# A change to a kernel

A Trainium2 kernel in raw Bass. Each change is traced through the code before it is run; then its result is given, and at the end why.

## The kernel

This version passes the check below. Parts that the changes do not touch are left out, as marked.

~~~python
from contextlib import ExitStack
import numpy as np
import concourse.bass as bass
import concourse.mybir as mybir
F32 = mybir.dt.float32
BF16 = mybir.dt.bfloat16
I32 = mybir.dt.int32
U32 = mybir.dt.uint32
ALU = mybir.AluOpType
ACT = mybir.ActivationFunctionType
AX = mybir.AxisListType
P = 128
NB, T, D = 16, 256, 128
NT = NB * T // P
H, DH = 16, 8
NP = H // 2
BLK = 64
NBLK = T // BLK
RANK = 8
LORA_SCALE = 16 / RANK
E, HID = 8, 512
VL = BLK
NC_H = HID // P
W2, NB1, CROW = HID, HID + NC_H * D, HID + NC_H * D + NC_H
WB = CROW + D
SLOT_TILES = (NB * T + E * (P - 1)) // P
ROW, ROW_TOKEN = D + 16, D
SLOT_ROWS = (SLOT_TILES + 3) // 4 * 4
ROWS_PER_P = SLOT_ROWS
EPS = 1e-5
LN_GROUPS = (slice(0, 4), slice(4, 8), slice(8, NT))
NEG = -1e30
PLACES_BOTH = ((2,), (5,), ())
PLACES_Q = ((0, 1), (3,), (4,))
PLACES_K = ((3, 4), (0,), (1,))
COPIES = [len(both) + len(q) + len(k) for both, q, k in zip(PLACES_BOTH, PLACES_Q, PLACES_K)]
PART_BUFS = 4
ROW_STEP = 8
CONST_SLOT, MAX_SLOT = 6, 7
FIRST_MAX, MAX_STEP = ROW_STEP + MAX_SLOT, 2 * ROW_STEP
MAX_PARTS = 4
HALF = 64
STACKS = 4
XT = ((0, 1), (1, 2)) + tuple((b, b + 2) for b in range(2, NB, 2))
NX = len(XT)
XT_OF = {b: m for m, (b0, b1) in enumerate(XT) for b in range(b0, b1)}
NORM_VEC, NORM_ACT = (0, 1), (2, 4, 5)
NORM_POOL = tuple(n for n in range(NT) if n not in NORM_VEC + NORM_ACT)
UNITS = ([(3, (p, p + 1)) for p in range(0, NP, 2)] + [(2, (p, p + 1)) for p in range(0, NP, 2)]
         + [(1, tuple(range(p, p + 4))) for p in (0, 4)] + [(0, tuple(range(NP)))])
NU = len(UNITS)
GROUPS = ((0, 1), (2, 3), (4, 5), (6, 7), (8, 9), (10,))
NG = len(GROUPS)
BURSTS = ((0, 1, 2, 3), (4, 5, 6, 7), (8, 9, 10))
NPV = len(BURSTS)
BURST_OF = {u: n for n, units in enumerate(BURSTS) for u in units}
BURST_AT = {2: (0, 0), 4: (0, 1), 0: (1, 2)}
PROBS = 8
AHEAD = 4
TURN_O, PROJECT, TURN_MAX, TURN_BACK, VALUES_OF, OUT = 1, 1, 2, 3, 3, 4
FIRST_SCATTER = NG + 2
FIRST_TILE = FIRST_SCATTER + NT + 3
TURNS = list(range(FIRST_TILE, FIRST_TILE + SLOT_TILES))
PLACES = [divmod(g, NG) for g in TURNS + [TURNS[-1] + 1]]
TILES_AT = {place: (t,) for t, place in enumerate(PLACES)}
SCATTER_AT = {divmod(FIRST_SCATTER + n, NG): n for n in range(NT)}
QUADS = (SLOT_TILES + 3) // 4
ROWS_PLACE = divmod(FIRST_TILE - 1, NG)
TURN_AT = {PLACES[max(4 * q - 2, 0)]: q for q in range(1, QUADS)} | {ROWS_PLACE: 0}
ROWS_AT = {PLACES[4 * q - 6]: q for q in range(2, QUADS)}
ZERO_CHUNKS = 5
CLEAR_AT = {(0, 0): 0, (0, 1): 1, (0, 2): 2, (0, 4): 3, (0, 5): 4}
EXPERT_AT = {(1 + e // 2, 4 + e % 2): e for e in range(E)}
K_ON_ACT = 2
CROW_AT = (5, 1)
CROW_SPREAD_AT = (5, 2)
XT_AT = {(0, g): (2 * g + 3, 2 * g + 4) for g in range((NX - 3) // 2)}
LOGITS_AT = {(0, g + 1): ms for (_, g), ms in XT_AT.items()}
CHOOSE_AT, COUNT_AT, RANK_AT = (0, 4), (0, 5), (1, 0)
CHUNK = 4
CHUNKS = NT // CHUNK
FIRST_LOAD = TURNS[-1] + 3
LOAD_AT = {divmod(FIRST_LOAD + c, NG): c for c in range(CHUNKS)}
GATE_AT = {divmod(FIRST_LOAD + 2 + c, NG): c for c in range(CHUNKS)}
PRODUCT_AT = {divmod(i * NG + g + 1, NG): c for (i, g), c in GATE_AT.items()}
GATED_AT = {max(divmod(i * NG + g + 1, NG), (2 * c + 3, 0)): c for (i, g), c in PRODUCT_AT.items() if c < CHUNKS - 1}
POOL_ADDS = 4
STORE_AT = {divmod(i * NG + g + 2, NG): c for (i, g), c in GATED_AT.items()}
def bank_uses():
    vec, act = [], []
# ... lines 91 to 104 left out
    for i in range(NB):
        for g, units in enumerate(GROUPS):
# ... lines 107 to 125 left out
                act.append(("counts",))
            if (i, g) == RANK_AT:
                vec.append(("rank",))
            if (i, g) == CROW_AT:
                vec.append(("crow",))
            if (i, g) == CROW_SPREAD_AT:
                vec += [("crow", 0), ("crow", 1)]
# ... lines 133 to 142 left out
VEC, ACTS = bank_uses()
def program(nc, x, w_dense, lora, br, b1, w_experts, const_f32, const_bf16, const_rows, zero_rows, out):
    x_tiles = x.rearrange("b (j p) d -> p (b j) d", p=P)
    out_tiles = out.rearrange("b (j p) d -> p (b j) d", p=P)
    xs_dram = nc.dram_tensor("sorted_rows", [SLOT_ROWS * P, ROW], F32).ap()
    y_dram = nc.dram_tensor("expert_rows", [(NT + SLOT_ROWS) * P, D], F32).ap()
    y_tiles = y_dram[0:NT * P].rearrange("(n p) d -> p n d", p=P)
    const_bf16, const_rows, zero_rows = (a.bitcast(BF16) for a in (const_bf16, const_rows, zero_rows))
    ctx = ExitStack()
    with ctx:
        def sb(name, shape, dt=F32):
            return ctx.enter_context(nc.sbuf_tensor(name, shape, dt))
        def sem(name):
            return ctx.enter_context(nc.semaphore(name))
        banks = [ctx.enter_context(nc.psum_tensor(f"bank{i}", [P, 512], F32)) for i in range(8)]
        vec_bank, act_bank, pv_bank = banks[0:4], banks[4:7], banks[7]
        cf = sb("cf", [P, 2 * P + 64 + NT + ROWS_PER_P])
        ident_f = cf[:, 0:P]
        ones_f = cf[:, P:2 * P]
        iota8 = cf[:, 2 * P:2 * P + 8]
        iota_tile = cf[0:1, 2 * P + 8:2 * P + 8 + SLOT_TILES]
        of_half = cf[:, 2 * P + 50:2 * P + 52]
        token_ids = cf[:, 2 * P + 64:2 * P + 64 + NT]
        spare_ids = cf[:, 2 * P + 64 + NT:]
        cb = sb("cb", [P, 2 * BLK + 2 * P + 2 * (NT + 1) * E + 2], BF16)
        mask_qk = cb[:, 0:BLK]
        mask_kq = cb[:, BLK:2 * BLK]
# ... lines 170 to 185 left out
        b1_cols = sb("b1_cols", [P, E, NC_H, E])
        zeros = sb("zeros", [P, D])
        x_all = sb("x_all", [P, NT, D])
        rows_all = sb("rows_all", [P, NT, ROW])
        xn_all = rows_all[:, :, 0:D]
        xnT_all = sb("xnT_all", [P, NB, T])
        s_all = xnT_all[:, :, :].rearrange("p b (j d) -> p (b j) d", d=D)
        stats = sb("stats", [P, NT, 6])
# ... lines 194 to 197 left out
        logits = sb("logits", [P, NT, E])
        onehot_b = sb("onehot_b", [P, NT, E], BF16)
        tile_counts = sb("tile_counts", [P, 2, P], BF16)
        r32 = sb("r32", [P, 4, NT])
        r8 = sb("r8", [P, 8, E])
        r8i = sb("r8i", [P, 2, E], I32)
        slot_of = sb("slot_of", [P, NT], U32)
        te_cmp = sb("te_cmp", [1, SLOT_TILES, E])
        te_f = sb("te_f", [1, 2, SLOT_TILES])
        tile_expert = sb("tile_expert", [1, SLOT_TILES], I32)
# ... lines 208 to 221 left out
        w_all = sb("w_all", [P, E, WB])
        w_slots = sb("w_slots", [P, 3, WB])
        w_slot = [w_slots[:, r] for r in range(3)]
        xs_slot = sb("xs_slot", [P, 2, 4, ROW])
        token_of = sb("token_of", [P, SLOT_ROWS], U32)
        xsT_slot = sb("xsT_slot", [P, 2, 4, P])
        crow_diag = hT[0:E, :, :, :].rearrange("p r c k -> p (r c k)").rearrange("p (e d) -> p e d", e=E)
        clear_src = w_all[:, :, :].rearrange("p e f -> p (e f)")[:, 0:ROWS_PER_P * ROW].rearrange("p (r d) -> p r d", d=ROW)
        rt = xs_slot[:, :, :, :].rearrange("p r j d -> p (r j d)")[:, 0:3 * NT * E].rearrange("p (c n) -> p c n", c=3)
        y_slot = sb("y_slot", [P, 3, D])
        y_tok = xn_all
        gate_e = [w_slot[r][:, 0:CHUNK * D].rearrange("p (j d) -> p j d", d=D) for r in range(2)]
        names = """x_in0 x_in1 x_in2 x_in3 x_in4 dense_in ident_in masks_in biases_in zero_src zero_rows_src zeros_out lora_ps w_eff_done experts_in
            var_done std_done nmr_done dve_seq xn_vec xn_pool xn_act lg_done part1_done part2_done part3_done
            q1_out0 q1_out1 q1_out2 q1_out3 q2_out0 q2_out1 q2_out2 q2_out3 q3_out0 q3_out1 q3_out2 q3_out3 nmax_zero max_zeroed0 max_zeroed1
            const_rows_in vd_zero vd_one onehot_done counts_done slots_done tile_expert_done scattered row_pads ids_done spare_src tokens_kept
            max_in0 max_in1 nmax1 nmax_r nmax2 nmax3
            v_half_done pv_ps oT_done rz_done b1_done b1_cols_done crow_diag_done
            w_done xs_in0 xs_in1 y_out0 y_out1 y_out2
            gathered0 gathered1 gathered2 gathered3 gathered4 gathered5 gathered6 gathered7 tanh_done gate_done gated_done
            added added_vec last_done stored""".split()
        S = {n: sem(n) for n in names}
        vec_full, vec_empty = ([sem(f"vec_{n}{k}") for k in range(4)] for n in ("full", "empty"))
        act_full, act_empty = ([sem(f"act_{n}{k}") for k in range(3)] for n in ("full", "empty"))
        def wait(eng, name, value):
            if value > 0:
                eng.wait_ge(S[name], value)
# ... lines 249 to 251 left out
        def wait_vec_full(eng, *key):
            k, use = VEC[key]
            eng.wait_ge(vec_full[k], use + 1)
            return vec_bank[k], vec_empty[k]
        def wait_act_full(eng, *key):
            k, use = ACTS[key]
            eng.wait_ge(act_full[k], use + 1)
            return act_bank[k], act_empty[k]
        def wait_vec_emptied(eng, *key):
            k, use = VEC[key]
            eng.wait_ge(vec_empty[k], use + 1)
        def wait_act_emptied(eng, *key):
            k, use = ACTS[key]
            eng.wait_ge(act_empty[k], use + 1)
        def store_q(eng, b, part):
            eng.wait_ge(S[f"part{part + 1}_done"], b + 1)
            for c in PLACES_Q[part]:
                eng.dma_start(q_all[c::ROW_STEP, b % STACKS], parts[:, b % PART_BUFS, part, 0]).then_inc(S[f"q{part + 1}_out{b % PART_BUFS}"], 16)
        def store_k(eng, b, part):
            eng.wait_ge(S[f"part{part + 1}_done"], b + 1)
            for c in PLACES_K[part]:
                eng.dma_start(k_all[c::ROW_STEP, b % STACKS], parts[:, b % PART_BUFS, part, 1]).then_inc(S[f"q{part + 1}_out{b % PART_BUFS}"], 16)
        block = ctx.enter_context(nc.Block())
        @block.sync
        def _(sp):
# ... lines 277 to 285 left out
            def clear_max_rows(b):
                wait_act_emptied(sp, "scores", b - STACKS, NU - 1)
                sp.dma_start(q_all[FIRST_MAX::MAX_STEP, b % STACKS], zero_rows.rearrange("x (p t) -> x p t", p=NP)).then_inc(S[f"max_zeroed{b % 2}"], 16)
            def store_both(b, part):
                sp.wait_ge(S[f"part{part + 1}_done"], b + 1)
                for c in PLACES_BOTH[part]:
                    sp.dma_start(qk_all[c::ROW_STEP, b % STACKS].rearrange("x p s t -> x p (s t)"),
                                 parts[:, b % PART_BUFS, part].rearrange("p s t -> p (s t)")).then_inc(S[f"q{part + 1}_out{b % PART_BUFS}"], 16)
            def load_max_rows(b):
                wait_act_emptied(sp, "nmax", b)
                sp.dma_start(q_all[FIRST_MAX::MAX_STEP, b % STACKS], nmaxT[b % 2][:, :]).then_inc(S[f"max_in{b % 2}"], 16)
            def clear_rows(c):
                if c == 0:
                    sp.wait_ge(S["zero_rows_src"], 1)
                rows = ROWS_PER_P // ZERO_CHUNKS
                sp.dma_start(xs_dram.rearrange("(p n r) d -> p n (r d)", p=P, n=ZERO_CHUNKS)[:, c],
                             clear_src[:, c * rows:(c + 1) * rows].rearrange("p r d -> p (r d)")).then_inc(S["zeros_out"], 16)
            for b in range(AHEAD):
                for part in range(3):
                    store_both(b, part)
# ... lines 306 to 308 left out
            load_max_rows(0)
            def load_expert(e):
                sp.dma_start(w_all[:, e, 0:NB1], w_experts[e]).then_inc(S["experts_in"], 16)
            def load_rows(q):
                tiles = min(4, SLOT_TILES - 4 * q)
                if q == 0:
                    sp.wait_ge(S["scattered"], 16 * NT)
                if q >= 2:
                    k, use = ACTS["rows", q - 2]
                    sp.wait_ge(act_full[k], use + 1)
                    sp.wait_ge(S["tokens_kept"], q - 1)
                sp.dma_start(xs_slot[:, q % 2, 0:tiles, :],
                             xs_dram[4 * q * P:(4 * q + tiles) * P].rearrange("(j p) d -> p j d", p=P)).then_inc(S[f"xs_in{q % 2}"], 16)
            def load_y(c):
                if c == 0:
                    for r in range(3):
                        sp.wait_ge(S[f"y_out{r}"], 16 * (SLOT_TILES // 3))
                tiles = slice(CHUNK * c, CHUNK * (c + 1))
                sp.dma_start(y_tok[:, tiles, :], y_tiles[:, tiles, :]).then_inc(S[f"gathered{c}"], 16)
# ... lines 328 to 334 left out
            for i in range(NB):
                for g in range(NG):
# ... lines 337 to 346 left out
                        if i > 0 and i + 3 < NB:
                            store_q(sp, i + 3, 2)
                            store_k(sp, i + 3, 2)
                    if (i, g) in CLEAR_AT:
                        clear_rows(CLEAR_AT[i, g])
                    if (i, g) in EXPERT_AT:
                        if EXPERT_AT[i, g] == 0:
                            sp.wait_ge(S["zeros_out"], 16 * ZERO_CHUNKS)
                        load_expert(EXPERT_AT[i, g])
                    if (i, g) == ROWS_PLACE:
                        load_rows(0)
                        load_rows(1)
                    if (i, g) in ROWS_AT:
                        load_rows(ROWS_AT[i, g])
                    if (i, g) in LOAD_AT:
                        load_y(LOAD_AT[i, g])
                    if (i, g) in STORE_AT:
# ... lines 364 to 373 left out
        def _(pool):
            pool.memset(zeros[:, :], 0.0).then_inc(S["zero_src"], 1)
            for r in range(2):
                pool.memset(v_diag[r][:, :, :, :], 0.0).then_inc(S["vd_zero"], 1)
            for r in range(2):
                pool.memset(nmax[r][:, :, :, :], 0.0).then_inc(S["nmax_zero"], 1)
            pool.memset(rows_all[:, :, D:], 0.0).then_inc(S["row_pads"], 1)
            pool.wait_ge(S["vd_zero"], 2)
            pool.wait_ge(S["ident_in"], 16)
            for r in range(2):
                pool.tensor_copy(v_halves[r][:, :, :, DH], of_half.unsqueeze(1).to_broadcast([P, NBLK * NP, 2])).then_inc(S["vd_one"], 1)
            pool.wait_ge(S["row_pads"], 1)
            pool.tensor_copy(rows_all[:, :, ROW_TOKEN].bitcast(U32), token_ids).then_inc(S["ids_done"], 1)
            def clear_rows():
                pool.memset(clear_src, 0.0).then_inc(S["spare_src"], 1)
                pool.wait_ge(S["spare_src"], 1)
                pool.tensor_copy(clear_src[:, :, ROW_TOKEN].bitcast(U32), spare_ids).then_inc(S["zero_rows_src"], 1)
            def third_part(b):
                r = b % PART_BUFS
                wait(pool, f"q3_out{r}", 16 * COPIES[2] * (b // PART_BUFS))
                pool.wait_ge(S["part2_done"], b + 1)
                pool.tensor_tensor(parts[:, r, 2], rem[:, b % 2], parts[:, r, 1], ALU.subtract).then_inc(S["part3_done"], 1)
            def normalise(n):
                pool.tensor_scalar(xn_all[:, n, :], x_all[:, n, :], rstd[:, n:n + 1], nmr[:, n:n + 1], ALU.mult, ALU.add).then_inc(S["xn_pool"], 1)
            def scatter(n):
                pool.indirect_dma_start(xs_dram[:, :], bass.IndirectOffsetOnAxis(slot_of[:, n:n + 1], axis=0),
                                        rows_all[:, n, :], None).then_inc(S["scattered"], 16)
            def keep_tokens(q):
                pool.wait_ge(S[f"xs_in{q % 2}"], 16 * (q // 2 + 1))
                tiles = min(4, SLOT_TILES - 4 * q)
                pool.tensor_copy(token_of[:, 4 * q:4 * q + tiles], xs_slot[:, q % 2, 0:tiles, ROW_TOKEN].bitcast(U32)).then_inc(S["tokens_kept"], 1)
            def scatter_y(t):
                wait_vec_emptied(pool, "y", t)
                pool.wait_ge(S["tokens_kept"], t // 4 + 1)
                pool.indirect_dma_start(y_dram[:, :], bass.IndirectOffsetOnAxis(token_of[:, t:t + 1], axis=0),
                                        y_slot[:, t % 3, :], None).then_inc(S[f"y_out{t % 3}"], 16)
            def add_x(c):
                pool.wait_ge(S["gated_done"], c + 1)
                tiles = slice(CHUNK * c, CHUNK * (c + 1))
                pool.tensor_tensor(y_tok[:, tiles, :], y_tok[:, tiles, :], x_all[:, tiles, :], ALU.add).then_inc(S["added"], 1)
            pool.wait_ge(S["nmr_done"], 1)
            normalise(3)
            clear_rows()
            third_part(0)
            pool.wait_ge(S["nmr_done"], 2)
            normalise(6)
# ... lines 420 to 425 left out
                normalise(n)
            for i in range(NB):
                for g, units in enumerate(GROUPS):
                    if (i, g) in SCATTER_AT:
                        n = SCATTER_AT[i, g]
                        if n == 0:
                            pool.wait_ge(S["ids_done"], 1)
                            pool.wait_ge(S["slots_done"], 1)
                            pool.wait_ge(S["zeros_out"], 16 * ZERO_CHUNKS)
                            pool.wait_ge(S["xn_vec"], len(NORM_VEC))
                            pool.wait_ge(S["xn_pool"], len(NORM_POOL))
                            pool.wait_ge(S["xn_act"], len(NORM_ACT))
                        wait_act_full(pool, "scores", i, units[0])
                        scatter(n)
                    if g == PROJECT + 1 and i + AHEAD < NB:
                        third_part(i + AHEAD)
                    if (i, g) in TURN_AT:
                        keep_tokens(TURN_AT[i, g])
                    for t in TILES_AT.get((i, g), ()):
                        if t > 0:
                            scatter_y(t - 1)
# ... lines 447 to 449 left out
        def _(act):
            act.dma_start(lora_sb, lora).then_inc(S["dense_in"], 16)
            act.dma_start(dense[:, :], w_dense).then_inc(S["dense_in"], 16)
            act.wait_ge(S["zero_src"], 1)
            act.activation(ln[:, 7, 0:1], zeros[:, 0:1], ACT.Sqrt)
            def load_const_rows(j):
                act.dma_start(qk_all[CONST_SLOT + j::ROW_STEP].rearrange("x b p s t -> x b (p s t)"),
                              const_rows[j].unsqueeze(1).to_broadcast([P // ROW_STEP, STACKS, 2 * NP * T])).then_inc(S["const_rows_in"], 16)
            load_const_rows(0)
            def deviation(group):
# ... lines 460 to 462 left out
            def normalise(n):
                act.wait_ge(S["nmr_done"], 1 if n < 4 else 2)
                act.activation(xn_all[:, n, :], x_all[:, n, :], ACT.Identity, bias=nmr[:, n:n + 1], scale=rstd[:, n:n + 1]).then_inc(S["xn_act"], 1)
            def keep_xT(m):
                b0, b1 = XT[m]
                bank, emptied = wait_act_full(act, "xT", m)
                act.activation(xnT_all[:, b0:b1, :].rearrange("p b t -> p (b t)"), bank[:, 0:(b1 - b0) * T], ACT.Copy).then_inc(emptied, 1)
# ... lines 470 to 539 left out
            def turn_rows(q):
                bank, emptied = wait_act_full(act, "rows", q)
                tiles = min(4, SLOT_TILES - 4 * q)
                act.activation(xsT_slot[:, q % 2, 0:tiles, :].rearrange("p j k -> p (j k)"), bank[:, 0:tiles * P], ACT.Copy).then_inc(emptied, 1)
            def copy_weights(t):
                e = act.value_load(tile_expert[0:1, t:t + 1], min_val=0, max_val=E - 1)
                if t >= 3:
                    wait_vec_emptied(act, "y", t - 3)
                act.activation(w_slot[t % 3], w_all[:, bass.ds(e, 1), :].rearrange("p o f -> p (o f)"), ACT.Copy).then_inc(S["w_done"], 1)
# ... lines 549 to 553 left out
            for i in range(NB):
                for g, units in enumerate(GROUPS):
# ... lines 556 to 577 left out
                    if (i, g) == ROWS_PLACE:
                        act.wait_ge(S["tile_expert_done"], 1)
                        act.wait_ge(S["b1_done"], 1)
                        act.wait_ge(S["experts_in"], 16 * E)
                        for h in range(2):
                            wait_vec_emptied(act, "crow", h)
                        copy_weights(0)
                    for m in XT_AT.get((i, g), ()):
                        keep_xT(m)
                    if (i, g) == COUNT_AT:
# ... lines 588 to 598 left out
        def _(dve):
            seq = [0]
            def then(ins):
                seq[0] += 1
                ins.then_inc(S["dve_seq"], 1)
                dve.wait_ge(S["dve_seq"], seq[0])
# ... lines 605 to 626 left out
            def normalise(n):
                dve.tensor_scalar(xn_all[:, n, :], x_all[:, n, :], rstd[:, n:n + 1], nmr[:, n:n + 1], ALU.mult, ALU.add).then_inc(S["xn_vec"], 1)
# ... lines 629 to 645 left out
            dve.tensor_scalar(w_eff[:, 0, :], w_eff[:, 0, :], float(DH) ** -0.5, None, ALU.mult).then_inc(S["w_eff_done"], 1)
# ... lines 647 to 694 left out
                dve.tensor_tensor(onehot_b[:, :, :], iota3, r32[:, 1, :].unsqueeze(2).to_broadcast(shape), ALU.is_equal).then_inc(S["onehot_done"], 1)
# ... lines 696 to 705 left out
            def token_slots():
                bank, emptied = wait_vec_full(dve, "rank")
                dve.tensor_tensor(m3[1], bank[:, 0:NT * E].rearrange("p (n e) -> p n e", e=E),
                                  r8[:, 4, :].unsqueeze(1).to_broadcast(shape), ALU.add).then_inc(emptied, 1)
                wait_vec_emptied(dve, "rank")
                then(dve.tensor_tensor(m3[2], m3[1], onehot_b[:, :, :], ALU.mult))
                then(dve.tensor_reduce(r32[:, 3, :], m3[2], AX.X, ALU.add))
                dve.tensor_copy(slot_of[:, :], r32[:, 3, :]).then_inc(S["slots_done"], 1)
            def tile_experts():
                te_shape = [1, SLOT_TILES, E]
                then(dve.tensor_tensor(te_cmp[:, :, :], iota_tile.unsqueeze(2).to_broadcast(te_shape),
                                       r8[0:1, 2, :].unsqueeze(1).to_broadcast(te_shape), ALU.is_ge))
                then(dve.tensor_reduce(te_f[:, 0, :], te_cmp[:, :, :], AX.X, ALU.add))
                then(dve.tensor_scalar(te_f[:, 1, :], te_f[:, 0, :], float(E - 1), None, ALU.min))
                dve.tensor_copy(tile_expert[:, :], te_f[:, 1, :]).then_inc(S["tile_expert_done"], 1)
            def bias_columns():
                dve.wait_ge(S["biases_in"], 32)
                dve.tensor_scalar(w_all[:, :, NB1:CROW], b1_sb[:, :, :], -1.0, None, ALU.mult).then_inc(S["b1_done"], 1)
                then(dve.tensor_scalar(b1_cols[:, :, :, :], b1_sb[:, :, :].unsqueeze(3).to_broadcast([P, E, NC_H, E]), 0.0, None, ALU.max))
                flat = b1_cols[:, :, :, :].rearrange("p e c k -> p (e c k)")
                for c in range(NC_H):
                    dve.tensor_copy(flat[:, c * E::NC_H * E + 1][:, 0:E], b1_sb[:, :, c]).then_inc(S["b1_cols_done"], 1)
# ... lines 728 to 765 left out
            def crow_to_diag():
                bank, emptied = wait_vec_full(dve, "crow")
                dve.tensor_tensor(crow_diag, bank[0:E, 0:D].unsqueeze(1).to_broadcast([E, E, D]),
                                  ident_f[0:E, 0:E].unsqueeze(2).to_broadcast([E, E, D]), ALU.mult).then_inc(emptied, 1)
# ... lines 770 to 780 left out
            def add_x(c, tiles):
                dve.wait_ge(S["gated_done"], c + 1)
                dve.tensor_tensor(y_tok[:, tiles, :], y_tok[:, tiles, :], x_all[:, tiles, :], ALU.add).then_inc(S["added_vec"], 1)
            for i in range(NB):
                for g, units in enumerate(GROUPS):
# ... lines 786 to 800 left out
                    if (i, g) == RANK_AT:
                        segments()
                        token_slots()
                    if (i, g) == (2, 1):
                        tile_experts()
                    if (i, g) == (2, 3):
                        bias_columns()
                    if (i, g) == CROW_AT:
                        crow_to_diag()
                    if (i, g) == CROW_SPREAD_AT:
# ... lines 811 to 836 left out
        def _(pe):
            def begin_vec(*key):
                k, use = VEC[key]
                if use > 0:
                    pe.wait_ge(vec_empty[k], use)
                return vec_bank[k], vec_full[k]
            def begin_act(*key):
                k, use = ACTS[key]
                if use > 0:
                    pe.wait_ge(act_empty[k], use)
                return act_bank[k], act_full[k]
# ... lines 848 to 859 left out
                for sem_name, tiles in (("xn_vec", NORM_VEC), ("xn_act", NORM_ACT), ("xn_pool", NORM_POOL)):
# ... lines 861 to 890 left out
            def count_tiles():
                pe.wait_ge(S["onehot_done"], 1)
                bank, full = begin_act("counts")
                oh = onehot_b[:, :, :].rearrange("p n e -> p (n e)")
                for h in range(2):
                    last = pe.matmul(bank[:, h:h + 1], oh[:, h * P:(h + 1) * P], one_b, start=(h == 0), stop=True, skip_group_check=True)
                last.then_inc(full, 1)
            def rank():
                wait_act_emptied(pe, "counts")
                bank, full = begin_vec("rank")
                pe.matmul(bank[:, 0:NT * E], before_b, onehot_b[:, :, :].rearrange("p n e -> p (n e)"), start=True, stop=False,
                          skip_group_check=True)
                for h in range(2):
                    for c0, c1 in ((0, NT * E), (NT * E, (NT + 1) * E)):
                        last = pe.matmul(bank[:, c0:c1], tile_counts[:, h, :], later_b[:, h, c0:c1], start=False, stop=(h == 1), skip_group_check=True)
                last.then_inc(full, 1)
            def stack_ready(b):
                for part in range(3):
                    pe.wait_ge(S[f"q{part + 1}_out{b % PART_BUFS}"], 16 * COPIES[part] * (b // PART_BUFS + 1))
                if b >= STACKS:
                    pe.wait_ge(S[f"max_zeroed{b % 2}"], 16 * ((b - STACKS) // 2 + 1))
# ... lines 912 to 1006 left out
                                     start=(j == 0), stop=True, skip_group_check=True)
                last.then_inc(full, 1)
            def turn_rows(q):
                pe.wait_ge(S[f"xs_in{q % 2}"], 16 * (q // 2 + 1))
                bank, full = begin_act("rows", q)
                for j in range(min(4, SLOT_TILES - 4 * q)):
                    last = pe.transpose(bank[:, j * P:(j + 1) * P], xs_slot[:, q % 2, j, 0:D], ident_f)
                last.then_inc(full, 1)
            def hidden(t):
                pe.wait_ge(S["w_done"], t + 1)
                wait_act_emptied(pe, "rows", t // 4)
                bank, full = begin_vec("hidden", t)
                for c in range(NC_H):
# ... lines 1020 to 1029 left out
            def constant_rows():
                pe.wait_ge(S["experts_in"], 16 * E)
                pe.wait_ge(S["b1_cols_done"], NC_H)
                bank, full = begin_vec("crow")
                for e in range(E):
                    for c in range(NC_H):
                        pe.matmul(bank[0:E, 0:D], b1_cols[:, e, c, :], w_all[:, e, W2 + c * D:W2 + (c + 1) * D], start=(e == 0 and c == 0), stop=False)
                pe.matmul(bank[0:E, 0:D], ones_f[0:E, 0:E], b2_sb, start=False, stop=True).then_inc(full, 1)
# ... lines 1038 to 1064 left out
            for i in range(NB):
                for g, units in enumerate(GROUPS):
# ... lines 1067 to 1089 left out
                        count_tiles()
                    if (i, g) == RANK_AT:
                        rank()
                    if (i, g) == CROW_AT:
                        constant_rows()
                    if (i, g) == CROW_SPREAD_AT:
                        spread_rows(0)
# ... lines 1097 to 1108 left out
def shape_constants():
    def bf16_bits(a):
        u = np.asarray(a, np.float32).view(np.uint32)
        return ((u + 0x7fff + ((u >> 16) & 1)) >> 16).astype(np.uint16)
    def value(bits):
        return (bits.astype(np.uint32) << 16).view(np.float32)
    f = np.zeros((P, 2 * P + 64 + NT + ROWS_PER_P), np.float32)
    f[:, 0:P] = np.eye(P)
    f[:, P:2 * P] = 1.0
    f[:, 2 * P:2 * P + E] = np.arange(E) - E
    f[:, 2 * P + 8:2 * P + 8 + SLOT_TILES] = np.arange(SLOT_TILES)
    f[0:BLK, 2 * P + 50] = 1
    f[BLK:, 2 * P + 51] = 1
    f[:, 2 * P + 64:2 * P + 64 + NT] = np.arange(P)[:, None] + P * np.arange(NT)
    f[:, 2 * P + 64 + NT:] = NT * P + np.arange(P * ROWS_PER_P).reshape(P, ROWS_PER_P)
    i, j = np.arange(P)[:, None] % BLK, np.arange(BLK)[None, :]
    n, m = np.arange(P)[:, None], np.arange(P)[None, :]
    rows, columns = np.arange(NT * E)[:, None], np.arange((NT + 1) * E)[None, :]
# ... lines 1127 to 1142 left out
    rows = np.stack([a.reshape(2, 2 * DH, NP, T) for a in (q, k)], axis=3).reshape(2, 2 * DH, 2 * NP * T)
    return f, bf16_bits(b), bf16_bits(rows)
def kernel(L0_attn_x, L0_attn_Wq, L0_attn_Aq, L0_attn_Bq, L0_attn_Wk, L0_attn_Ak, L0_attn_Bk, L0_attn_Wv, L0_attn_Av,
# ... lines 1146 to 1169 left out
    args = [nc.dram_tensor(n, a.shape, mybir.dt.from_np(a.dtype), kind="ExternalInput").ap() for n, a in arrays.items()]
    out = nc.dram_tensor("out", (NB, T, D), F32, kind="ExternalOutput").ap()
# ... lines 1172 to 1175 left out
~~~

## The check

Each version is built for the chip and then run in the instruction-level simulator with its race detector on. The run must end, and the outputs must be finite and agree with the reference within bounds. A version can fail by a data race, a semaphore race, a deadlock, NaN or inf, wrong values, a read of memory that it has not written, or a refusal by the build. The simulator fills memory that was never written with NaN and refuses most reads of bytes that still belong to an earlier tile. The race detector takes semaphore waits and drains, with what follows from them, as order. Queue order serves between TensorE's matmuls and transposes, except in the row-tile case below; on another engine it does not order a compute instruction's write after an earlier compute instruction's read, whatever the distance. It also counts as data races, when nothing orders them, two engines on one PSUM bank and 32-partition quadrant, reads included; two matmuls from different row tiles of one tiling mode into one bank and quadrant; and two Pool instructions in which different Q7 cores both read or both write the same 16 partitions, the cores being counted from each operand's start partition. A wait on an engine's compute instruction covers its earlier compute instructions. Most reads of SBUF or PSUM bytes last written under another tensor's name are refused, padding included.

## Change 1, to the kernel above

~~~diff
--- before.py
+++ after.py
@@ -24,9 +24,7 @@
 W2, NB1, CROW = HID, HID + NC_H * D, HID + NC_H * D + NC_H
 WB = CROW + D
 SLOT_TILES = (NB * T + E * (P - 1)) // P
-ROW, ROW_TOKEN = D + 16, D
 SLOT_ROWS = (SLOT_TILES + 3) // 4 * 4
-ROWS_PER_P = SLOT_ROWS
 EPS = 1e-5
 LN_GROUPS = (slice(0, 4), slice(4, 8), slice(8, NT))
 NEG = -1e30
@@ -58,28 +56,31 @@
 PROBS = 8
 AHEAD = 4
 TURN_O, PROJECT, TURN_MAX, TURN_BACK, VALUES_OF, OUT = 1, 1, 2, 3, 3, 4
-FIRST_SCATTER = NG + 2
-FIRST_TILE = FIRST_SCATTER + NT + 3
-TURNS = list(range(FIRST_TILE, FIRST_TILE + SLOT_TILES))
-PLACES = [divmod(g, NG) for g in TURNS + [TURNS[-1] + 1]]
+ROWS_TURN = 2 * NG + 4
+TILE_OFFSETS = (1, 2, 4, 5)
+TURNS = [ROWS_TURN + t // 4 * NG + TILE_OFFSETS[t % 4] for t in range(SLOT_TILES + 1)]
+PLACES = [divmod(g, NG) for g in TURNS]
 TILES_AT = {place: (t,) for t, place in enumerate(PLACES)}
-SCATTER_AT = {divmod(FIRST_SCATTER + n, NG): n for n in range(NT)}
 QUADS = (SLOT_TILES + 3) // 4
-ROWS_PLACE = divmod(FIRST_TILE - 1, NG)
-TURN_AT = {PLACES[max(4 * q - 2, 0)]: q for q in range(1, QUADS)} | {ROWS_PLACE: 0}
-ROWS_AT = {PLACES[4 * q - 6]: q for q in range(2, QUADS)}
-ZERO_CHUNKS = 5
-CLEAR_AT = {(0, 0): 0, (0, 1): 1, (0, 2): 2, (0, 4): 3, (0, 5): 4}
-EXPERT_AT = {(1 + e // 2, 4 + e % 2): e for e in range(E)}
+ROWS_PLACE = divmod(ROWS_TURN, NG)
+TURN_AT = {PLACES[4 * q - 2]: q for q in range(1, QUADS)} | {ROWS_PLACE: 0}
+FETCH_AT = {divmod(ROWS_TURN - 3, NG): (0, 1), divmod(ROWS_TURN - 2, NG): (2, 3)}
+FETCH_AT |= {divmod(ROWS_TURN - 1 + j, NG): (4 + j,) for j in range(4)}
+FETCH_AT |= {PLACES[t - 8]: (t,) for t in range(8, SLOT_TILES)}
+EXPERT_AT = {(0, g): g for g in range(NG)} | {(1, 1): 6, (1, 2): 7}
+KEEP_ROWS_AT = {(0, 3): 0, (0, 4): 1, (0, 5): 2, (1, 4): 3}
 K_ON_ACT = 2
-CROW_AT = (5, 1)
-CROW_SPREAD_AT = (5, 2)
+CROW_AT = (2, 2)
+CROW_SPREAD_AT = (2, 3)
 XT_AT = {(0, g): (2 * g + 3, 2 * g + 4) for g in range((NX - 3) // 2)}
 LOGITS_AT = {(0, g + 1): ms for (_, g), ms in XT_AT.items()}
 CHOOSE_AT, COUNT_AT, RANK_AT = (0, 4), (0, 5), (1, 0)
+HOT_AT = {(1, 1): "high", (1, 2): 0, (1, 3): 1, (1, 4): "ids"}
+HOT_VEC, HOT_POOL = (0, 1), (2, 3)
+IDS_AT = (1, 5)
 CHUNK = 4
 CHUNKS = NT // CHUNK
-FIRST_LOAD = TURNS[-1] + 3
+FIRST_LOAD = TURNS[-1] + 2
 LOAD_AT = {divmod(FIRST_LOAD + c, NG): c for c in range(CHUNKS)}
 GATE_AT = {divmod(FIRST_LOAD + 2 + c, NG): c for c in range(CHUNKS)}
 PRODUCT_AT = {divmod(i * NG + g + 1, NG): c for (i, g), c in GATE_AT.items()}
@@ -126,6 +127,8 @@
                 act.append(("counts",))
             if (i, g) == RANK_AT:
                 vec.append(("rank",))
+            if (i, g) == IDS_AT:
+                vec.append(("ids",))
             if (i, g) == CROW_AT:
                 vec.append(("crow",))
             if (i, g) == CROW_SPREAD_AT:
@@ -144,7 +147,8 @@
 def program(nc, x, w_dense, lora, br, b1, w_experts, const_f32, const_bf16, const_rows, zero_rows, out):
     x_tiles = x.rearrange("b (j p) d -> p (b j) d", p=P)
     out_tiles = out.rearrange("b (j p) d -> p (b j) d", p=P)
-    xs_dram = nc.dram_tensor("sorted_rows", [SLOT_ROWS * P, ROW], F32).ap()
+    xn_dram = nc.dram_tensor("normalised_rows", [NT * P, D], F32).ap()
+    xn_tiles = xn_dram.rearrange("(n p) d -> p n d", p=P)
     y_dram = nc.dram_tensor("expert_rows", [(NT + SLOT_ROWS) * P, D], F32).ap()
     y_tiles = y_dram[0:NT * P].rearrange("(n p) d -> p n d", p=P)
     const_bf16, const_rows, zero_rows = (a.bitcast(BF16) for a in (const_bf16, const_rows, zero_rows))
@@ -156,14 +160,17 @@
             return ctx.enter_context(nc.semaphore(name))
         banks = [ctx.enter_context(nc.psum_tensor(f"bank{i}", [P, 512], F32)) for i in range(8)]
         vec_bank, act_bank, pv_bank = banks[0:4], banks[4:7], banks[7]
-        cf = sb("cf", [P, 2 * P + 64 + NT + ROWS_PER_P])
+        cf = sb("cf", [P, 3 * P + 64 + NT + SLOT_ROWS])
         ident_f = cf[:, 0:P]
         ones_f = cf[:, P:2 * P]
         iota8 = cf[:, 2 * P:2 * P + 8]
         iota_tile = cf[0:1, 2 * P + 8:2 * P + 8 + SLOT_TILES]
         of_half = cf[:, 2 * P + 50:2 * P + 52]
-        token_ids = cf[:, 2 * P + 64:2 * P + 64 + NT]
-        spare_ids = cf[:, 2 * P + 64 + NT:]
+        iota_slot = cf[:, 2 * P + 8:2 * P + 8 + SLOT_ROWS]
+        place1 = cf[:, 2 * P + 52:2 * P + 53]
+        tile_ids = cf[:, 2 * P + 64:2 * P + 64 + NT]
+        spare_ids = cf[:, 2 * P + 64 + NT:2 * P + 64 + NT + SLOT_ROWS]
+        iota_row = cf[:, 2 * P + 64 + NT + SLOT_ROWS:]
         cb = sb("cb", [P, 2 * BLK + 2 * P + 2 * (NT + 1) * E + 2], BF16)
         mask_qk = cb[:, 0:BLK]
         mask_kq = cb[:, BLK:2 * BLK]
@@ -186,8 +193,7 @@
         b1_cols = sb("b1_cols", [P, E, NC_H, E])
         zeros = sb("zeros", [P, D])
         x_all = sb("x_all", [P, NT, D])
-        rows_all = sb("rows_all", [P, NT, ROW])
-        xn_all = rows_all[:, :, 0:D]
+        xn_all = sb("xn_all", [P, NT, D])
         xnT_all = sb("xnT_all", [P, NB, T])
         s_all = xnT_all[:, :, :].rearrange("p b (j d) -> p (b j) d", d=D)
         stats = sb("stats", [P, NT, 6])
@@ -198,10 +204,11 @@
         logits = sb("logits", [P, NT, E])
         onehot_b = sb("onehot_b", [P, NT, E], BF16)
         tile_counts = sb("tile_counts", [P, 2, P], BF16)
-        r32 = sb("r32", [P, 4, NT])
+        r32 = sb("r32", [P, 6, NT])
+        r32i = sb("r32i", [P, 2, NT], I32)
+        r40 = sb("r40", [P, 2, SLOT_ROWS])
         r8 = sb("r8", [P, 8, E])
         r8i = sb("r8i", [P, 2, E], I32)
-        slot_of = sb("slot_of", [P, NT], U32)
         te_cmp = sb("te_cmp", [1, SLOT_TILES, E])
         te_f = sb("te_f", [1, 2, SLOT_TILES])
         tile_expert = sb("tile_expert", [1, SLOT_TILES], I32)
@@ -222,19 +229,22 @@
         w_all = sb("w_all", [P, E, WB])
         w_slots = sb("w_slots", [P, 3, WB])
         w_slot = [w_slots[:, r] for r in range(3)]
-        xs_slot = sb("xs_slot", [P, 2, 4, ROW])
+        xs_slot = sb("xs_slot", [P, 2, 4, D])
+        from_row = sb("from_row", [P, SLOT_ROWS], U32)
         token_of = sb("token_of", [P, SLOT_ROWS], U32)
         xsT_slot = sb("xsT_slot", [P, 2, 4, P])
         crow_diag = hT[0:E, :, :, :].rearrange("p r c k -> p (r c k)").rearrange("p (e d) -> p e d", e=E)
-        clear_src = w_all[:, :, :].rearrange("p e f -> p (e f)")[:, 0:ROWS_PER_P * ROW].rearrange("p (r d) -> p r d", d=ROW)
+        w_flat = w_slots[:, :, :].rearrange("p r f -> p (r f)")
+        row_hot = w_flat[:, 0:NT * P // 2].bitcast(BF16).rearrange("p (n m) -> p n m", m=P)
+        tile_hot = w_flat[:, NT * P // 2:NT * P // 2 + NT * SLOT_ROWS].bitcast(BF16).rearrange("p (n c h) -> p n c h", c=2, h=SLOT_ROWS)
         rt = xs_slot[:, :, :, :].rearrange("p r j d -> p (r j d)")[:, 0:3 * NT * E].rearrange("p (c n) -> p c n", c=3)
         y_slot = sb("y_slot", [P, 3, D])
         y_tok = xn_all
         gate_e = [w_slot[r][:, 0:CHUNK * D].rearrange("p (j d) -> p j d", d=D) for r in range(2)]
-        names = """x_in0 x_in1 x_in2 x_in3 x_in4 dense_in ident_in masks_in biases_in zero_src zero_rows_src zeros_out lora_ps w_eff_done experts_in
+        names = """x_in0 x_in1 x_in2 x_in3 x_in4 dense_in ident_in masks_in biases_in zero_src lora_ps w_eff_done experts_in
             var_done std_done nmr_done dve_seq xn_vec xn_pool xn_act lg_done part1_done part2_done part3_done
             q1_out0 q1_out1 q1_out2 q1_out3 q2_out0 q2_out1 q2_out2 q2_out3 q3_out0 q3_out1 q3_out2 q3_out3 nmax_zero max_zeroed0 max_zeroed1
-            const_rows_in vd_zero vd_one onehot_done counts_done slots_done tile_expert_done scattered row_pads ids_done spare_src tokens_kept
+            const_rows_in vd_zero vd_one onehot_done slots_done tile_hot_done row_hot_vec row_hot_pool rows_done tokens_done rows_kept tile_expert_done
             max_in0 max_in1 nmax1 nmax_r nmax2 nmax3
             v_half_done pv_ps oT_done rz_done b1_done b1_cols_done crow_diag_done
             w_done xs_in0 xs_in1 y_out0 y_out1 y_out2
@@ -294,12 +304,12 @@
             def load_max_rows(b):
                 wait_act_emptied(sp, "nmax", b)
                 sp.dma_start(q_all[FIRST_MAX::MAX_STEP, b % STACKS], nmaxT[b % 2][:, :]).then_inc(S[f"max_in{b % 2}"], 16)
-            def clear_rows(c):
+            def keep_rows(c):
                 if c == 0:
-                    sp.wait_ge(S["zero_rows_src"], 1)
-                rows = ROWS_PER_P // ZERO_CHUNKS
-                sp.dma_start(xs_dram.rearrange("(p n r) d -> p n (r d)", p=P, n=ZERO_CHUNKS)[:, c],
-                             clear_src[:, c * rows:(c + 1) * rows].rearrange("p r d -> p (r d)")).then_inc(S["zeros_out"], 16)
+                    sp.wait_ge(S["xn_vec"], len(NORM_VEC))
+                    sp.wait_ge(S["xn_act"], len(NORM_ACT))
+                sp.wait_ge(S["xn_pool"], len([n for n in NORM_POOL if n < 8 * (c + 1)]))
+                sp.dma_start(xn_tiles[:, 8 * c:8 * (c + 1), :], xn_all[:, 8 * c:8 * (c + 1), :]).then_inc(S["rows_kept"], 16)
             for b in range(AHEAD):
                 for part in range(3):
                     store_both(b, part)
@@ -309,16 +319,6 @@
             load_max_rows(0)
             def load_expert(e):
                 sp.dma_start(w_all[:, e, 0:NB1], w_experts[e]).then_inc(S["experts_in"], 16)
-            def load_rows(q):
-                tiles = min(4, SLOT_TILES - 4 * q)
-                if q == 0:
-                    sp.wait_ge(S["scattered"], 16 * NT)
-                if q >= 2:
-                    k, use = ACTS["rows", q - 2]
-                    sp.wait_ge(act_full[k], use + 1)
-                    sp.wait_ge(S["tokens_kept"], q - 1)
-                sp.dma_start(xs_slot[:, q % 2, 0:tiles, :],
-                             xs_dram[4 * q * P:(4 * q + tiles) * P].rearrange("(j p) d -> p j d", p=P)).then_inc(S[f"xs_in{q % 2}"], 16)
             def load_y(c):
                 if c == 0:
                     for r in range(3):
@@ -347,17 +347,10 @@
                         if i > 0 and i + 3 < NB:
                             store_q(sp, i + 3, 2)
                             store_k(sp, i + 3, 2)
-                    if (i, g) in CLEAR_AT:
-                        clear_rows(CLEAR_AT[i, g])
                     if (i, g) in EXPERT_AT:
-                        if EXPERT_AT[i, g] == 0:
-                            sp.wait_ge(S["zeros_out"], 16 * ZERO_CHUNKS)
                         load_expert(EXPERT_AT[i, g])
-                    if (i, g) == ROWS_PLACE:
-                        load_rows(0)
-                        load_rows(1)
-                    if (i, g) in ROWS_AT:
-                        load_rows(ROWS_AT[i, g])
+                    if (i, g) in KEEP_ROWS_AT:
+                        keep_rows(KEEP_ROWS_AT[i, g])
                     if (i, g) in LOAD_AT:
                         load_y(LOAD_AT[i, g])
                     if (i, g) in STORE_AT:
@@ -377,17 +370,10 @@
                 pool.memset(v_diag[r][:, :, :, :], 0.0).then_inc(S["vd_zero"], 1)
             for r in range(2):
                 pool.memset(nmax[r][:, :, :, :], 0.0).then_inc(S["nmax_zero"], 1)
-            pool.memset(rows_all[:, :, D:], 0.0).then_inc(S["row_pads"], 1)
             pool.wait_ge(S["vd_zero"], 2)
             pool.wait_ge(S["ident_in"], 16)
             for r in range(2):
                 pool.tensor_copy(v_halves[r][:, :, :, DH], of_half.unsqueeze(1).to_broadcast([P, NBLK * NP, 2])).then_inc(S["vd_one"], 1)
-            pool.wait_ge(S["row_pads"], 1)
-            pool.tensor_copy(rows_all[:, :, ROW_TOKEN].bitcast(U32), token_ids).then_inc(S["ids_done"], 1)
-            def clear_rows():
-                pool.memset(clear_src, 0.0).then_inc(S["spare_src"], 1)
-                pool.wait_ge(S["spare_src"], 1)
-                pool.tensor_copy(clear_src[:, :, ROW_TOKEN].bitcast(U32), spare_ids).then_inc(S["zero_rows_src"], 1)
             def third_part(b):
                 r = b % PART_BUFS
                 wait(pool, f"q3_out{r}", 16 * COPIES[2] * (b // PART_BUFS))
@@ -395,16 +381,23 @@
                 pool.tensor_tensor(parts[:, r, 2], rem[:, b % 2], parts[:, r, 1], ALU.subtract).then_inc(S["part3_done"], 1)
             def normalise(n):
                 pool.tensor_scalar(xn_all[:, n, :], x_all[:, n, :], rstd[:, n:n + 1], nmr[:, n:n + 1], ALU.mult, ALU.add).then_inc(S["xn_pool"], 1)
-            def scatter(n):
-                pool.indirect_dma_start(xs_dram[:, :], bass.IndirectOffsetOnAxis(slot_of[:, n:n + 1], axis=0),
-                                        rows_all[:, n, :], None).then_inc(S["scattered"], 16)
-            def keep_tokens(q):
-                pool.wait_ge(S[f"xs_in{q % 2}"], 16 * (q // 2 + 1))
-                tiles = min(4, SLOT_TILES - 4 * q)
-                pool.tensor_copy(token_of[:, 4 * q:4 * q + tiles], xs_slot[:, q % 2, 0:tiles, ROW_TOKEN].bitcast(U32)).then_inc(S["tokens_kept"], 1)
+            def row_onehot(c):
+                tiles = slice(8 * c, 8 * (c + 1))
+                pool.tensor_tensor(row_hot[:, tiles, :], iota_row.unsqueeze(1).to_broadcast([P, 8, P]),
+                                   r32[:, 5, tiles].unsqueeze(2).to_broadcast([P, 8, P]), ALU.is_equal).then_inc(S["row_hot_pool"], 1)
+            def fetch_rows(t):
+                q = t // 4
+                if t == 0:
+                    pool.wait_ge(S["rows_done"], 1)
+                    pool.wait_ge(S["rows_kept"], 16 * 4)
+                if q >= 2:
+                    wait_act_full(pool, "rows", q - 2)
+                pool.indirect_dma_start(xs_slot[:, q % 2, t % 4, :], None, xn_dram[:, :],
+                                        bass.IndirectOffsetOnAxis(from_row[:, t:t + 1], axis=0)).then_inc(S[f"xs_in{q % 2}"], 16)
             def scatter_y(t):
                 wait_vec_emptied(pool, "y", t)
-                pool.wait_ge(S["tokens_kept"], t // 4 + 1)
+                if t == 0:
+                    pool.wait_ge(S["tokens_done"], 1)
                 pool.indirect_dma_start(y_dram[:, :], bass.IndirectOffsetOnAxis(token_of[:, t:t + 1], axis=0),
                                         y_slot[:, t % 3, :], None).then_inc(S[f"y_out{t % 3}"], 16)
             def add_x(c):
@@ -413,7 +406,6 @@
                 pool.tensor_tensor(y_tok[:, tiles, :], y_tok[:, tiles, :], x_all[:, tiles, :], ALU.add).then_inc(S["added"], 1)
             pool.wait_ge(S["nmr_done"], 1)
             normalise(3)
-            clear_rows()
             third_part(0)
             pool.wait_ge(S["nmr_done"], 2)
             normalise(6)
@@ -426,21 +418,15 @@
                 normalise(n)
             for i in range(NB):
                 for g, units in enumerate(GROUPS):
-                    if (i, g) in SCATTER_AT:
-                        n = SCATTER_AT[i, g]
-                        if n == 0:
-                            pool.wait_ge(S["ids_done"], 1)
-                            pool.wait_ge(S["slots_done"], 1)
-                            pool.wait_ge(S["zeros_out"], 16 * ZERO_CHUNKS)
-                            pool.wait_ge(S["xn_vec"], len(NORM_VEC))
-                            pool.wait_ge(S["xn_pool"], len(NORM_POOL))
-                            pool.wait_ge(S["xn_act"], len(NORM_ACT))
-                        wait_act_full(pool, "scores", i, units[0])
-                        scatter(n)
                     if g == PROJECT + 1 and i + AHEAD < NB:
                         third_part(i + AHEAD)
-                    if (i, g) in TURN_AT:
-                        keep_tokens(TURN_AT[i, g])
+                    if (i, g) == (1, 1):
+                        pool.wait_ge(S["slots_done"], 1)
+                        for c in HOT_POOL:
+                            row_onehot(c)
+                    for t in FETCH_AT.get((i, g), ()):
+                        wait_act_full(pool, "scores", i, units[t % 4 // 2 % len(units)])
+                        fetch_rows(t)
                     for t in TILES_AT.get((i, g), ()):
                         if t > 0:
                             scatter_y(t - 1)
@@ -581,6 +567,7 @@
                         act.wait_ge(S["experts_in"], 16 * E)
                         for h in range(2):
                             wait_vec_emptied(act, "crow", h)
+                        wait_vec_full(act, "ids")
                         copy_weights(0)
                     for m in XT_AT.get((i, g), ()):
                         keep_xT(m)
@@ -710,7 +697,30 @@
                 wait_vec_emptied(dve, "rank")
                 then(dve.tensor_tensor(m3[2], m3[1], onehot_b[:, :, :], ALU.mult))
                 then(dve.tensor_reduce(r32[:, 3, :], m3[2], AX.X, ALU.add))
-                dve.tensor_copy(slot_of[:, :], r32[:, 3, :]).then_inc(S["slots_done"], 1)
+                then(dve.tensor_copy(r32i[:, 0, :], r32[:, 3, :]))
+                then(dve.tensor_scalar(r32i[:, 1, :], r32i[:, 0, :], P.bit_length() - 1, None, ALU.arith_shift_right))
+                then(dve.tensor_copy(r32[:, 4, :], r32i[:, 1, :]))
+                dve.scalar_tensor_tensor(r32[:, 5, :], r32[:, 4, :], -float(P), r32[:, 3, :], ALU.mult, ALU.add).then_inc(S["slots_done"], 1)
+            def tile_onehot():
+                hot = [P, NT, SLOT_ROWS]
+                then(dve.tensor_tensor(tile_hot[:, :, 0, :], iota_slot.unsqueeze(1).to_broadcast(hot),
+                                       r32[:, 4, :].unsqueeze(2).to_broadcast(hot), ALU.is_equal))
+            def tile_numbers():
+                then(dve.tensor_tensor(tile_hot[:, :, 1, :], tile_hot[:, :, 0, :], tile_ids.unsqueeze(2).to_broadcast([P, NT, SLOT_ROWS]), ALU.mult))
+                dve.tensor_scalar(tile_hot[:, :, 0, :], tile_hot[:, :, 0, :], place1, None, ALU.mult).then_inc(S["tile_hot_done"], 1)
+            def row_onehot(c):
+                dve.wait_ge(S["slots_done"], 1)
+                tiles = slice(8 * c, 8 * (c + 1))
+                dve.tensor_tensor(row_hot[:, tiles, :], iota_row.unsqueeze(1).to_broadcast([P, 8, P]),
+                                  r32[:, 5, tiles].unsqueeze(2).to_broadcast([P, 8, P]), ALU.is_equal).then_inc(S["row_hot_vec"], 1)
+            def keep_ids():
+                bank, emptied = wait_vec_full(dve, "ids")
+                then(dve.tensor_copy(r40[:, 0, :], bank[:, 0:SLOT_ROWS]))
+                dve.scalar_tensor_tensor(r40[:, 1, :], bank[:, SLOT_ROWS:2 * SLOT_ROWS], float(P), r40[:, 0, :], ALU.mult, ALU.add).then_inc(emptied, 1)
+                wait_vec_emptied(dve, "ids")
+                dve.tensor_scalar(from_row[:, :], r40[:, 1, :], -1.0, 0.0, ALU.add, ALU.max).then_inc(S["rows_done"], 1)
+                then(dve.scalar_tensor_tensor(r40[:, 0, :], r40[:, 1, :], 0.0, spare_ids, ALU.is_equal, ALU.mult))
+                dve.scalar_tensor_tensor(token_of[:, :], r40[:, 1, :], -1.0, r40[:, 0, :], ALU.add, ALU.add).then_inc(S["tokens_done"], 1)
             def tile_experts():
                 te_shape = [1, SLOT_TILES, E]
                 then(dve.tensor_tensor(te_cmp[:, :, :], iota_tile.unsqueeze(2).to_broadcast(te_shape),
@@ -801,10 +811,19 @@
                     if (i, g) == RANK_AT:
                         segments()
                         token_slots()
-                    if (i, g) == (2, 1):
+                    if (i, g) == (0, 2):
+                        bias_columns()
+                    if (i, g) in HOT_AT:
+                        if HOT_AT[i, g] == "high":
+                            tile_onehot()
+                        elif HOT_AT[i, g] == "ids":
+                            tile_numbers()
+                        else:
+                            row_onehot(HOT_AT[i, g])
+                    if (i, g) == IDS_AT:
+                        keep_ids()
+                    if (i, g) == (2, 0):
                         tile_experts()
-                    if (i, g) == (2, 3):
-                        bias_columns()
                     if (i, g) == CROW_AT:
                         crow_to_diag()
                     if (i, g) == CROW_SPREAD_AT:
@@ -903,6 +922,17 @@
                 for h in range(2):
                     for c0, c1 in ((0, NT * E), (NT * E, (NT + 1) * E)):
                         last = pe.matmul(bank[:, c0:c1], tile_counts[:, h, :], later_b[:, h, c0:c1], start=False, stop=(h == 1), skip_group_check=True)
+                last.then_inc(full, 1)
+            def slot_tokens():
+                pe.wait_ge(S["tile_hot_done"], 1)
+                bank, full = begin_vec("ids")
+                for n in range(NT):
+                    if n // 8 in HOT_VEC:
+                        pe.wait_ge(S["row_hot_vec"], n // 8 + 1)
+                    else:
+                        pe.wait_ge(S["row_hot_pool"], n // 8 + 1 - len(HOT_VEC))
+                    last = pe.matmul(bank[:, 0:2 * SLOT_ROWS], row_hot[:, n, :], tile_hot[:, n].rearrange("p c h -> p (c h)"),
+                                     start=(n == 0), stop=(n == NT - 1))
                 last.then_inc(full, 1)
             def stack_ready(b):
                 for part in range(3):
@@ -1090,6 +1120,8 @@
                         count_tiles()
                     if (i, g) == RANK_AT:
                         rank()
+                    if (i, g) == IDS_AT:
+                        slot_tokens()
                     if (i, g) == CROW_AT:
                         constant_rows()
                     if (i, g) == CROW_SPREAD_AT:
@@ -1112,15 +1144,17 @@
         return ((u + 0x7fff + ((u >> 16) & 1)) >> 16).astype(np.uint16)
     def value(bits):
         return (bits.astype(np.uint32) << 16).view(np.float32)
-    f = np.zeros((P, 2 * P + 64 + NT + ROWS_PER_P), np.float32)
+    f = np.zeros((P, 3 * P + 64 + NT + SLOT_ROWS), np.float32)
     f[:, 0:P] = np.eye(P)
     f[:, P:2 * P] = 1.0
     f[:, 2 * P:2 * P + E] = np.arange(E) - E
-    f[:, 2 * P + 8:2 * P + 8 + SLOT_TILES] = np.arange(SLOT_TILES)
+    f[:, 2 * P + 8:2 * P + 8 + SLOT_ROWS] = np.arange(SLOT_ROWS)
+    f[:, 2 * P + 52] = np.arange(P) + 1
     f[0:BLK, 2 * P + 50] = 1
     f[BLK:, 2 * P + 51] = 1
-    f[:, 2 * P + 64:2 * P + 64 + NT] = np.arange(P)[:, None] + P * np.arange(NT)
-    f[:, 2 * P + 64 + NT:] = NT * P + np.arange(P * ROWS_PER_P).reshape(P, ROWS_PER_P)
+    f[:, 2 * P + 64:2 * P + 64 + NT] = np.arange(NT)
+    f[:, 2 * P + 64 + NT:2 * P + 64 + NT + SLOT_ROWS] = NT * P + 1 + np.arange(P * SLOT_ROWS).reshape(P, SLOT_ROWS)
+    f[:, 2 * P + 64 + NT + SLOT_ROWS:] = np.arange(P)
     i, j = np.arange(P)[:, None] % BLK, np.arange(BLK)[None, :]
     n, m = np.arange(P)[:, None], np.arange(P)[None, :]
     rows, columns = np.arange(NT * E)[:, None], np.arange((NT + 1) * E)[None, :]
~~~

### Trace

1. The diff, in order.
 - Constants: `ROW`, `ROWS_PER_P` and the scatter and clear schedules go. `ROWS_TURN`, `TILE_OFFSETS`, `FETCH_AT`, `KEEP_ROWS_AT`, `HOT_AT` and `IDS_AT` come; `EXPERT_AT`, `CROW_AT` and `FIRST_LOAD` move.
 - `bank_uses`: an `ids` use of a VEC bank.
 - DRAM and SBUF: `xs_dram` becomes `xn_dram`; `xn_all` is its own tensor. `r32` grows; `r32i`, `r40` and `from_row` are new; `xs_slot` rows shrink to D. `row_hot` and `tile_hot` overlay `w_slots`.
 - Semaphores: the clear, scatter and `tokens_kept` names go; `rows_kept`, `tile_hot_done`, `row_hot_vec`, `row_hot_pool`, `rows_done` and `tokens_done` come.
 - SP: `keep_rows` replaces `clear_rows`; `load_rows` goes.
 - Pool: `row_onehot` and `fetch_rows` replace `scatter` and `keep_tokens`.
 - ACT: one more wait before `copy_weights(0)`.
 - DVE: remainders, one-hots and `keep_ids`; `bias_columns` and `tile_experts` move.
 - PE: `slot_tokens`. Then the host constants.

2. Sizes. NT=32, SLOT_TILES=5112//128=39, SLOT_ROWS=40, NG=6, QUADS=10. WB=512+512+4+128=1156, so `w_slots` has 3468 floats per partition. `row_hot` takes 2048 and `tile_hot` 32*40=1280, 3328 in all, which fits. `cf` columns: iota_slot 8..47, of_half 50..51, place1 52; none overlap. The `ids` output is 80 fp32 columns, inside one bank.

3. Schedule. TURNS: t=0 at 17, t=1 at 18, t=2 at 20, t=3 at 21, t=4 at 23, t=38 at 74, t=39 at 75. Loads run at turns 77 to 84 of 96, so the tail fits. `TURN_AT`: quad 0 at 16, quad 1 at `PLACES[2]`=20, quad 9 at `PLACES[34]`=68.

4. Are the routing values produced in order? Pool waits for `slots_done` before its one-hots, and DVE's `row_onehot` waits too. `tile_onehot` reads `r32[:, 4, :]`, written under `then`. Tile = slot>>7 and row = slot-128*tile, both small integers exact in bf16. The matmul sums (p+1) and the tile number per slot; `keep_ids` forms 128*n+p+1, subtracts 1 and clamps at 0. An empty slot gives token -1+4097+k=4096+k, the spare region of `y_dram`. This closes on `ALU.add, ALU.max` and the `spare_ids` product.

5. Does `copy_weights(0)` overwrite the one-hots too early? ACT gets `wait_vec_full(act, "ids")`, raised by the last matmul of `slot_tokens`. That covers PE's earlier reads, and those follow the one-hot writes through `tile_hot_done`, `row_hot_vec` and `row_hot_pool`. Closed.

6. Removed waits. `zeros_out` guarded the overlay of `clear_src` on `w_all`; that overlay is gone, so early expert loads meet no other writer. `bias_columns` at (0,2) writes columns NB1:CROW, which `load_expert` (0:NB1) does not touch. `crow_diag` at (2,2) uses `hT` before tile 0 at turn 17. `keep_rows` waits for all VEC and ACT normalisations and for a count of Pool's; `fetch_rows(0)` waits `rows_kept` at 64, the full total of four DMAs.

7. Now `xs_in`. Before, one `load_rows(q)` moved a whole quad and added 16, and PE's `turn_rows` waited `16 * (q // 2 + 1)`. Now `fetch_rows(t)` issues one indirect DMA per tile, each with `.then_inc(S[f"xs_in{q % 2}"], 16)`. A full quad adds 64. Is PE's wait changed? The PE hunks are at old lines 903 and 1090, with offsets 19, then 19+11=30, matching 1120-1090, so nothing between them changed. `turn_rows` still reads `pe.wait_ge(S[f"xs_in{q % 2}"], 16 * (q // 2 + 1))`.

8. Run it for q=0. Turn 13: Pool issues tiles 0 and 1; turn 14: tiles 2 and 3, all on `xs_in0`, total 64. At turn 16 PE waits `xs_in0` >= 16, then transposes `xs_slot[:, 0, j, 0:D]` for j=0..3. Could queue order close this? The Trainium skill's DMA page says that two DMAs in flight sharing a semaphore can satisfy a wait before either has fully landed, since another's engine completions fill the count, and that DMAs through one engine are not ordered at completion. So the 16 can be made of increments from any of the four DMAs. That is a semaphore race at the wait, and the reads of tiles 0 to 3 are also unordered with their writes.

9. Does another wait cover them? On PE's printed path there is only `begin_act("rows", 0)`, a wait on a bank being emptied.

10. `FETCH_AT` as a dictionary. The comprehension `ROWS_TURN - 1 + j` gives 15:(4,), 16:(5,), 17:(6,), 18:(7,). Then `FETCH_AT |= {PLACES[t - 8]: (t,)}` puts t=8 at `PLACES[0]`=17 and t=9 at `PLACES[1]`=18. `|=` replaces the values, so tiles 6 and 7 are never fetched.

11. The effect: `turn_rows(1)` at turn 20 waits `xs_in1` >= 16, which tiles 4 and 5 meet, so no hang. It reads `xs_slot[:, 1, 2]` and `[:, 1, 3]`, floats 768 to 1023 of the row. The overlay `rt` covers 0 to 767, so no printed line has written them: NaN there. This is certain but comes at turn 20, after the wait at turn 16.

12. Can anything stop the build or hang before turn 16? The new operands are SBUF for Pool, with at most one PSUM tensor per DVE instruction (`keep_ids` copies one half out first). The shift writes int32 from int32. The `ids` use is listed beside `rank` in `bank_uses`; the rest of that function is partly left out. No printed obstacle appears.

13. Ranking. First: PE's wait of 16 at turn 16 on a semaphore that four unordered DMAs raise, present on every schedule. With it goes the data race on tiles 0 to 3, which is how the fault is named if only the accesses are compared. Then the unwritten rows of tiles 6 and 7. The forecast is a failure, reported at the wait as a semaphore race, with the data race as the nearest alternative.

Verdict before the run: it fails with a semaphore race (chance of passing: 2 in 100).

### Result

The version was refused by the build.

~~~text
AssertionError: tensor_tensor on nc.gpsimd: is_equal with in0 dt.float32, in1 dt.float32 and out dt.bfloat16 has no Pool-engine datapath: with a floating-point out the Pool engine runs only pow, or add, subtract and mult on floating-point inputs (neuron-cc: NCC_IBIR766 "the Pool engine only supports pow/add/subtract/mult for float TensorTensor", or NCC_IXCG966 / NCC_IXCG083 when in0 is a 32- or 64-bit integer); use nc.vector.tensor_tensor
  line 1206, in kernel: program(nc, *args, out)
  line 366, in program: @block.gpsimd
  line 426, in _: row_onehot(c)
  line 386, in row_onehot: pool.tensor_tensor(row_hot[:, tiles, :], iota_row.unsqueeze(1).to_broadcast([P, 8, P]),
~~~

## Trying a fix

The build refuses line 386, the Pool `tensor_tensor` in `row_onehot`, called from line 426. Its inputs `iota_row` and `r32[:, 5, tiles]` are float32, and `row_hot` is bfloat16. The change introduced that instruction, with `HOT_POOL = (2, 3)`. DVE already has the same helper for chunks 0 and 1, so it should make all four before (1, 5), and PE should count them on `row_hot_vec`. The refusal hid the faults of steps 7 to 11: `turn_rows` must count 16 per fetched tile, with three tiles in quad 9, and tiles 6 and 7 need keys that 17 and 18 do not replace.

~~~diff
--- before.py
+++ after.py
@@ -66,5 +66,5 @@
 TURN_AT = {PLACES[4 * q - 2]: q for q in range(1, QUADS)} | {ROWS_PLACE: 0}
 FETCH_AT = {divmod(ROWS_TURN - 3, NG): (0, 1), divmod(ROWS_TURN - 2, NG): (2, 3)}
-FETCH_AT |= {divmod(ROWS_TURN - 1 + j, NG): (4 + j,) for j in range(4)}
+FETCH_AT |= {divmod(ROWS_TURN - 1 + j, NG): (4 + 2 * j, 5 + 2 * j) for j in range(2)}
 FETCH_AT |= {PLACES[t - 8]: (t,) for t in range(8, SLOT_TILES)}
 EXPERT_AT = {(0, g): g for g in range(NG)} | {(1, 1): 6, (1, 2): 7}
@@ -76,6 +76,5 @@
 LOGITS_AT = {(0, g + 1): ms for (_, g), ms in XT_AT.items()}
 CHOOSE_AT, COUNT_AT, RANK_AT = (0, 4), (0, 5), (1, 0)
-HOT_AT = {(1, 1): "high", (1, 2): 0, (1, 3): 1, (1, 4): "ids"}
-HOT_VEC, HOT_POOL = (0, 1), (2, 3)
+HOT_AT = {(1, 1): "high", (1, 2): (0, 1), (1, 3): (2, 3), (1, 4): "ids"}
 IDS_AT = (1, 5)
 CHUNK = 4
@@ -245,5 +244,5 @@
             var_done std_done nmr_done dve_seq xn_vec xn_pool xn_act lg_done part1_done part2_done part3_done
             q1_out0 q1_out1 q1_out2 q1_out3 q2_out0 q2_out1 q2_out2 q2_out3 q3_out0 q3_out1 q3_out2 q3_out3 nmax_zero max_zeroed0 max_zeroed1
-            const_rows_in vd_zero vd_one onehot_done slots_done tile_hot_done row_hot_vec row_hot_pool rows_done tokens_done rows_kept tile_expert_done
+            const_rows_in vd_zero vd_one onehot_done slots_done tile_hot_done row_hot_vec rows_done tokens_done rows_kept tile_expert_done
             max_in0 max_in1 nmax1 nmax_r nmax2 nmax3
             v_half_done pv_ps oT_done rz_done b1_done b1_cols_done crow_diag_done
@@ -382,8 +381,4 @@
             def normalise(n):
                 pool.tensor_scalar(xn_all[:, n, :], x_all[:, n, :], rstd[:, n:n + 1], nmr[:, n:n + 1], ALU.mult, ALU.add).then_inc(S["xn_pool"], 1)
-            def row_onehot(c):
-                tiles = slice(8 * c, 8 * (c + 1))
-                pool.tensor_tensor(row_hot[:, tiles, :], iota_row.unsqueeze(1).to_broadcast([P, 8, P]),
-                                   r32[:, 5, tiles].unsqueeze(2).to_broadcast([P, 8, P]), ALU.is_equal).then_inc(S["row_hot_pool"], 1)
             def fetch_rows(t):
                 q = t // 4
@@ -421,8 +416,4 @@
                     if g == PROJECT + 1 and i + AHEAD < NB:
                         third_part(i + AHEAD)
-                    if (i, g) == (1, 1):
-                        pool.wait_ge(S["slots_done"], 1)
-                        for c in HOT_POOL:
-                            row_onehot(c)
                     for t in FETCH_AT.get((i, g), ()):
                         wait_act_full(pool, "scores", i, units[t % 4 // 2 % len(units)])
@@ -820,5 +811,6 @@
                             tile_numbers()
                         else:
-                            row_onehot(HOT_AT[i, g])
+                            for c in HOT_AT[i, g]:
+                                row_onehot(c)
                     if (i, g) == IDS_AT:
                         keep_ids()
@@ -928,8 +920,5 @@
                 bank, full = begin_vec("ids")
                 for n in range(NT):
-                    if n // 8 in HOT_VEC:
-                        pe.wait_ge(S["row_hot_vec"], n // 8 + 1)
-                    else:
-                        pe.wait_ge(S["row_hot_pool"], n // 8 + 1 - len(HOT_VEC))
+                    pe.wait_ge(S["row_hot_vec"], n // 8 + 1)
                     last = pe.matmul(bank[:, 0:2 * SLOT_ROWS], row_hot[:, n, :], tile_hot[:, n].rearrange("p c h -> p (c h)"),
                                      start=(n == 0), stop=(n == NT - 1))
@@ -1038,5 +1027,5 @@
                 last.then_inc(full, 1)
             def turn_rows(q):
-                pe.wait_ge(S[f"xs_in{q % 2}"], 16 * (q // 2 + 1))
+                pe.wait_ge(S[f"xs_in{q % 2}"], 16 * (4 * (q // 2) + min(4, SLOT_TILES - 4 * q)))
                 bank, full = begin_act("rows", q)
                 for j in range(min(4, SLOT_TILES - 4 * q)):
~~~

DVE makes all four chunks by (1, 3), and PE waits for counts 1 to 4 before (1, 5) uses them. Fetches of tiles 4 to 7 move to turns 15 and 16, clear of 17 and 18, so all 39 tiles arrive. PE waits for 64 at quad 0 and 304 at quad 9, each the full total then issued, and later fetches follow its transposes. The remaining risk is a bank order or schedule in left-out lines, or another operand refused by the build; a pass is more likely than not. Chance of passing: 69 in 100.

The patched version passed the check.

The run confirms that the patched version builds and passes the simulated check; it was not run on a chip. Moving the compares to DVE cures the refusal. It gives up Pool's share of the one-hots, two chunks of four, and PE waits for a whole quad before its first transpose of that quad. The new fetch places and the `xs_in` count passed with it. Tile 4 was already fetched at turn 15, so only tiles 5 to 7 moved.

## Why change 1 failed

The rule stands in the build's message: the operation is judged together with its input and output dtypes, and a compare is outside what Pool's `tensor_tensor` can run with a floating-point output. The builder asserts while it makes the instruction, so no wait, count or address enters into it.

Before the change no printed instruction on Pool compares: its printed `tensor_tensor` calls are `ALU.subtract` and `ALU.add`, while `onehot_b` was compared into bfloat16 on `dve`.

On a chip. The build refuses this version, so no program exists and nothing reaches a chip.

The trace in hindsight. Step 12 went wrong in "No printed obstacle appears". Its sentence "The new operands are SBUF for Pool" is true, but for Pool it checked only the memory and not the operation with its dtypes, so `is_equal` there went unexamined.

Step 13 then ranked run-time faults first, and its forecast of a semaphore race, like the verdict, was wrong: a refused build comes before any run.

Steps 7 to 11 recount correctly, but no run shows those faults, since the version that has them never ran. The patched version has neither. PE waits for 16 for each tile fetched on that semaphore, up to and including the quad that it turns, and tiles 4 to 7 are fetched at turns 15 and 16, so the later `|=`, which starts at turn 17, overwrites none.

To carry over. When a change puts a `tensor_tensor` on Pool, check the operation together with its input and output dtypes against what Pool `tensor_tensor` supports, before tracing any run-time order.
